# A change to a kernel

A Trainium2 kernel in raw Bass for eight cores. Each change is traced through the code before it is run; then its result is given, and at the end why.

## The inputs

From the reference program:

~~~python
kernel_name = 'mk_sandwich_d1_jaxref_1024_deebfe'
def setup_inputs(seed: int = 0):
    np.random.seed(seed)
    _w = jnp.asarray
    def _L0_attn_setup():
        import jax, jax.numpy as jnp
        import numpy as np
        NUM_HEADS = 16
        HIDDEN = 1024
        HEAD_DIM = HIDDEN // NUM_HEADS
        def _split_heads(x):
            b, s, d = x.shape
            return x.reshape(b, s, NUM_HEADS, HEAD_DIM).transpose(0, 2, 1, 3)
        key = jax.random.key(seed)
        ks = jax.random.split(key, 9)
        B, S, D = (2, 2048, HIDDEN)
        scale = 1.0 / np.sqrt(D)
        inp = {'X': jax.random.normal(ks[0], (B, S, D), dtype=jnp.float32), 'Wq': jax.random.normal(ks[1], (D, D), dtype=jnp.float32) * scale, 'bq': jnp.zeros((D,), dtype=jnp.float32), 'Wk': jax.random.normal(ks[2], (D, D), dtype=jnp.float32) * scale, 'bk': jnp.zeros((D,), dtype=jnp.float32), 'Wv': jax.random.normal(ks[3], (D, D), dtype=jnp.float32) * scale, 'bv': jnp.zeros((D,), dtype=jnp.float32), 'Wo': jax.random.normal(ks[4], (D, D), dtype=jnp.float32) * scale, 'bo': jnp.zeros((D,), dtype=jnp.float32)}
        return inp
    _L0_attn_in = _L0_attn_setup()
    def _L0_ffn_setup():
        import jax, jax.numpy as jnp
        import numpy as np
        DIM = 1024
        HIDDEN = 3072
        SCALE = 1.0 / 127.0
        def _dequant(w_int, dtype):
            return w_int.astype(dtype) * jnp.asarray(SCALE, dtype)
        key = jax.random.key(seed)
        k_x, k_g, k_u, k_d = jax.random.split(key, 4)
        x = jax.random.normal(k_x, (4, 2048, DIM), dtype=jnp.float32)
        w_gate = jax.random.randint(k_g, (HIDDEN, DIM), -127, 128, dtype=jnp.int32)
        w_up = jax.random.randint(k_u, (HIDDEN, DIM), -127, 128, dtype=jnp.int32)
        w_down = jax.random.randint(k_d, (DIM, HIDDEN), -127, 128, dtype=jnp.int32)
        return {'x': x, 'w_gate': w_gate, 'w_up': w_up, 'w_down': w_down}
    _L0_ffn_in = _L0_ffn_setup()
    _d = {
        "L0_attn_X": _L0_attn_in["X"],
        "L0_attn_Wq": _L0_attn_in["Wq"],
        "L0_attn_bq": _L0_attn_in["bq"],
        "L0_attn_Wk": _L0_attn_in["Wk"],
        "L0_attn_bk": _L0_attn_in["bk"],
        "L0_attn_Wv": _L0_attn_in["Wv"],
        "L0_attn_bv": _L0_attn_in["bv"],
        "L0_attn_Wo": _L0_attn_in["Wo"],
        "L0_attn_bo": _L0_attn_in["bo"],
        "L0_ffn_w_gate": _L0_ffn_in["w_gate"],
        "L0_ffn_w_up": _L0_ffn_in["w_up"],
        "L0_ffn_w_down": _L0_ffn_in["w_down"],
    }
    _x0 = _d["L0_attn_X"]
    _d["L0_attn_X"] = jax.random.normal(jax.random.fold_in(jax.random.key(seed), 1), (8, 2048, 1024), dtype=_x0.dtype)
    del _x0
    return _d
~~~

## The kernel

This version passes the check below. Parts that the changes do not touch are left out, as marked.

~~~python
import numpy as np
import ml_dtypes
import concourse.bass as bass
import concourse.mybir as mybir
from concourse.bass_utils import run_bass_kernel_spmd
F32 = mybir.dt.float32
BF16 = mybir.dt.bfloat16
I32 = mybir.dt.int32
AF = mybir.ActivationFunctionType
ALU = mybir.AluOpType
AX = mybir.AxisListType
S = 2048
D = 1024
FF = 3072
NJ = S // 128
NB = S // 512
ND = D // 128
NHC = FF // 128
EPS = 1e-5
EPS_F = EPS * 127.0 ** 4
QSCALE = 0.125
UNITS = []
GROUP_END = {}
GROUP_BEGIN = {}
# ... lines 25 to 34 left out
NU = len(UNITS)
PER_PAIR = NU // ND
def is_diag(u):
    return UNITS[u][2] >= 4 * UNITS[u][1]
# ... lines 39 to 110 left out
    yield ("fin", GROUP_END[NU - 1])
    left = [ev for u in sorted(due) for ev in due[u]]
    for ev in left:
        yield ev
GU_ORDER = [(hc, si) for si in range(NB) for hc in range(4)]
NPL = len(GU_ORDER)
ST_ORDER = ([(hc, pr) for hc in range(4, NHC - 2) for pr in range(2)]
            + [(hc, pr) for pr in range(2) for hc in range(NHC - 2, NHC)])
NST = len(ST_ORDER)
ST_FIRST = {}
ST_LAST = {}
PAIR_LAST = {}
for _n, (_hc, _pr) in enumerate(ST_ORDER):
    ST_FIRST.setdefault(_hc, _n)
    ST_LAST[_hc] = _n
    PAIR_LAST[_pr] = _n
NSUM = 5
WD_GROUPS = [8, 6, 8, 2]
WD_GROUP = [g for g, size in enumerate(WD_GROUPS) for _ in range(size)]
def post_walk():
    n = 0
    def wo(j):
        for h in range(2):
            for i in range(4):
                yield ("wo", j, h, i)
        yield ("lnz", j)
        yield ("lnx", j - 1)
        yield ("sq", j - 1)
    yield ("sq", 2)
    yield ("yn", 0)
    yield ("yn", 1)
    yield from wo(4)
    yield ("recip", 31)
    yield ("t2", 0)
    yield ("t2", 1)
    yield ("yn", 2)
    yield ("yn", 3)
    yield from wo(5)
    yield ("t2", 2)
    yield ("t2", 3)
    yield ("yn", 4)
    yield from wo(6)
    yield ("scale", 31)
    for j in range(7, NJ):
        yield ("t2", j - 3)
        yield ("yn", j - 2)
        yield from wo(j)
        yield ("gu", n)
        n += 1
        if j in (12, 13, 14):
            yield ("cmb", 0, j - 12)
    yield ("t2", NJ - 3)
    yield ("yn", NJ - 2)
    yield ("lnx", NJ - 1)
    yield ("sq", NJ - 1)
    yield ("gu", n)
    yield ("t2", NJ - 2)
    yield ("yn", NJ - 1)
    yield ("gu", n + 1)
    yield ("t2", NJ - 1)
    n += 2
    yield ("cmb", 0, 3)
    yield ("cmb", 0, 4)
    while n < NPL:
        yield ("gu", n)
        if NPL - n >= 2 and n >= NPL - 4:
            yield ("cmb", 1, n - (NPL - 4))
        n += 1
    yield ("cmb", 1, 3)
    yield ("cmb", 1, 4)
    for n in range(NST):
        yield ("st", n)
def full_walk():
    for ev in attention_walk():
        if ev not in (("recip", 31), ("scale", 31)):
            yield ev
    yield from post_walk()
def build_program():
    nc = bass.Bass("TRN2", target_bir_lowering=False)
    dX = nc.dram_tensor("x", [S, D], F32, kind="ExternalInput").ap()
    dWqk = nc.dram_tensor("wqk", [ND, 128, 2048], F32, kind="ExternalInput").ap()
    dWv = nc.dram_tensor("wv", [2, 128, 4096], F32, kind="ExternalInput").ap()
    dWo = nc.dram_tensor("wo", [ND, 128, 1024], F32, kind="ExternalInput").ap()
    dBq = nc.dram_tensor("bqr", [128, ND], F32, kind="ExternalInput").ap()
    dBk = nc.dram_tensor("bkr", [128, ND], F32, kind="ExternalInput").ap()
    dBv = nc.dram_tensor("bvr", [128, D], F32, kind="ExternalInput").ap()
    dBo = nc.dram_tensor("bor", [128, D], F32, kind="ExternalInput").ap()
    dWgu = nc.dram_tensor("wgu", [NHC, 128, 2048], I32, kind="ExternalInput").ap()
    dWd = nc.dram_tensor("wd", [NHC, 128, 1024], I32, kind="ExternalInput").ap()
    dCst = nc.dram_tensor("consts", [128, 640], BF16, kind="ExternalInput").ap()
    dY = nc.dram_tensor("y", [S, D], F32, kind="ExternalOutput").ap()
    dDen = nc.dram_tensor("den", [32, 2, 512], F32, kind="Internal").ap()
    dInv = nc.dram_tensor("inv", [32, 2, 512], F32, kind="Internal").ap()
    dX1 = nc.dram_tensor("x1", [S, D], F32, kind="Internal").ap()
# ... lines 205 to 214 left out
    def sbuf(name, cols, dtype, where, plus=0):
        return nc.alloc_sbuf_tensor_at(name, [128, cols], dtype, offset=at[where] + plus)
# ... lines 217 to 232 left out
    s_junk = sbuf("s_junk", 1024, BF16, "junk")
    s_small = sbuf("s_small", 624, F32, "small")
    s_x0 = sbuf("s_x0", 6144, F32, "p")
    s_h = sbuf("s_h", 49152, BF16, "v")
    s_gp = [sbuf("s_gp0", 2048, BF16, "k"), sbuf("s_gp1", 2048, BF16, "k", 4096),
            sbuf("s_gp2", 2048, BF16, "bv"), sbuf("s_gp3", 2048, BF16, "wqk", 4096)]
    s_wr = [sbuf("s_wr0", 2048, BF16, "wv"), sbuf("s_wr1", 2048, BF16, "wv", 4096),
            sbuf("s_wr2", 2048, BF16, "wqk", 8192)]
    s_wn = [sbuf("s_wn0", 1536, BF16, "q2"), sbuf("s_wn1", 1536, BF16, "q2", 3072),
            sbuf("s_wn2", 1536, BF16, "bo")]
    s_m3 = [sbuf("s_m30", 512, F32, "xn"), sbuf("s_m31", 512, F32, "bv", 2048)]
    s_m4 = [sbuf("s_m40", 512, F32, "xn", 2048), sbuf("s_m41", 512, F32, "junk")]
    s_m1 = [sbuf("s_m10", 512, F32, "bv"), sbuf("s_m11", 512, F32, "q2", 6144)]
    s_g11 = [sbuf("s_g110", 512, BF16, "xn"), sbuf("s_g111", 512, BF16, "bv", 2048)]
    s_xc = sbuf("s_xc", 12288, BF16, "p")
    s_xy = sbuf("s_xy", 4096, F32, "xt", 16384)
    s_xa = sbuf("s_xa", 4096, F32, "xt", 16384)
    s_xb = sbuf("s_xb", 8192, F32, "v", 16384)
    s_z = sbuf("s_z", 2048, F32, "q2")
    s_wdt = [sbuf("s_wd%d" % i, 1024, BF16, w, off) for i, (w, off) in enumerate(
        [("xs", 2048 * k) for k in range(8)]
        + [("xt", 2048 * k) for k in range(8)]
        + [("p", 2048 * k) for k in range(8)])]
    IDT = s_cst[:, 0:128]
    MASK2 = s_cst[:, 128:384]
    ONES = s_cst[:, 384:512]
    NEG8 = s_cst[:, 512:640]
# ... lines 260 to 274 left out
    ps = nc.alloc_psum_tensor("ps", [128, 4096], F32)
    def bank(i):
        return ps[:, 512 * i:512 * (i + 1)]
    def two(i):
        return ps[:, 512 * i:512 * (i + 2)]
# ... lines 280 to 295 left out
    m_gs = [sem("gu_raw_in%d" % i) for i in range(3)]
    m_wd = [sem("wd_in%d" % i) for i in range(len(WD_GROUPS))]
# ... lines 298 to 310 left out
    m_ve = sem("v_out")
# ... lines 312 to 323 left out
    m_sc = sem("score_pe")
# ... lines 325 to 332 left out
    m_ze = sem("z_out")
    m_x1 = sem("x1_out")
# ... lines 335 to 345 left out
    m_ws = sem("w_sum")
    m_sp = sem("product_pe")
    m_mc = sem("product_copied")
# ... lines 349 to 356 left out
    def xt(si, kc, lo, n):
        o = 4096 * si + 512 * kc + lo
        return s_xt[:, o:o + n]
    def xt_tile(j):
        return s_xt[:, 4096 * (j // 4):4096 * (j // 4 + 1)].rearrange(
            "p (c n) -> p c n", c=ND)[:, :, 128 * (j % 4):128 * (j % 4 + 1)]
    def q_at(c):
        return s_q[:, S * c:S * (c + 1)]
    def k_at(c):
        return s_k[:, S * (c % 2):S * (c % 2 + 1)]
    def v_at(j, c):
        return s_v[:, 192 * (ND * j + c):192 * (ND * j + c + 1)]
    def wqk_at(c, w):
        o = 2048 * (c % 3) + (0 if w == "q" else 1024)
        return s_wqk[:, o:o + 1024]
    def wo_at(c):
        if c < 4:
            return s_wv[:, 1024 * c:1024 * (c + 1)]
        if c < 6:
            return s_wqk[:, 4096 + 1024 * (c - 4):4096 + 1024 * (c - 3)]
        return s_wqk[:, 1024 * (c - 6):1024 * (c - 5)]
    def p_at(u):
        return s_p[:, 1024 * (u % 6):1024 * (u % 6 + 1)]
    def oab(g, i):
        o = 1024 * (g % 3) + 512 * i
        return s_oab[:, o:o + 512]
    def r_at(g):
        return s_r[:, 512 * (g % 2):512 * (g % 2 + 1)]
    def x_at(j):
        return s_xy[:, 1024 * (j % 4):1024 * (j % 4 + 1)]
    def x_blk(pr, name):
        si = 2 * pr
        if name in ("b11", "s7"):
            o = 4096 * si + (2048 if name == "s7" else 0)
        elif name in ("s6", "b22"):
            o = 4096 * (si + 1) + (2048 if name == "b22" else 0)
        else:
            o = 6144 * pr + 2048 * ("s1", "s3", "s4").index(name)
            return s_xc[:, o:o + 2048]
        return s_xt[:, o:o + 2048]
    def w_blk(hc, name):
        k = (hc - 4) % 3
        if name in ("w1", "w2", "w5"):
            o = 512 * ("w1", "w2", "w5").index(name)
            return s_wn[k][:, o:o + 512]
        o = 512 * ("a11", "w7", "w6", "a22").index(name)
        return s_wr[k][:, o:o + 512]
    def x0_at(j):
        k = j % 10
        return s_x0[:, 1024 * k:1024 * (k + 1)] if k < 6 else s_xs[:, 1024 * (k - 6):1024 * (k - 5)]
    def x2_at(j):
        if j < 4:
            return s_xs[:, 1024 * j:1024 * (j + 1)]
        if j < 8:
            return s_xa[:, 1024 * (j - 4):1024 * (j - 3)]
        return s_xb[:, 1024 * (j - 8):1024 * (j - 7)]
    def xn_at(j):
        return s_xn[:, 1024 * (j % 2):1024 * (j % 2 + 1)]
    def z_at(j):
        return s_z[:, 1024 * (j % 2):1024 * (j % 2 + 1)]
    def h_at(hc, lo, n):
        return s_h[:, S * hc + lo:S * hc + lo + n]
    def bst_at(j, h):
        return bst[:, 12 * (j % 4) + 6 * h:12 * (j % 4) + 6 * h + 6]
    def mean_at(j):
        return agg[:, 2 * (j % 4):2 * (j % 4) + 1]
    def var_at(j):
        return agg[:, 2 * (j % 4) + 1:2 * (j % 4) + 2]
    def lncell(j, i):
        return lnc[:, 16 * (j % 4) + i:16 * (j % 4) + i + 1]
    VE0 = NJ
    def pe_prog(pe):
        bank_free = {}
        n = {"qk": 0, "v": 0, "nrm": 0, "f": 0, "wo": 0, "t": 0}
        def claim(b):
            if b in bank_free:
                pe.wait_ge(*bank_free.pop(b))
        def fbank():
            return 6 + n["f"] % 2
        def v_piece(half, j, i, b):
            if i == 0:
                claim(b)
                pe.wait_ge(m_wv, 16 * (half + 1))
            for kc in (2 * i, 2 * i + 1):
                m = pe.matmul(bank(b), xt(j // 4, kc, 128 * (j % 4), 128),
                              s_wv[:, 512 * kc:512 * (kc + 1)], start=(kc == 0), stop=(kc == ND - 1))
            if i == 3:
                m.then_inc(m_vp, 1)
                n["v"] += 1
                bank_free[b] = (m_ve, n["v"])
        def qk_piece(w, c, si, i, b):
            if i == 0:
                claim(b)
                pe.wait_ge(m_wqk[c % 3], 16 * (c // 3 + 1))
            for kc in (2 * i, 2 * i + 1):
                m = pe.matmul(bank(b), wqk_at(c, w)[:, 128 * kc:128 * (kc + 1)], xt(si, kc, 0, 512),
                              start=(kc == 0), stop=(kc == ND - 1))
            if i == 3:
                m.then_inc(m_qp, 1)
                n["qk"] += 1
                bank_free[b] = (m_q0, n["qk"]) if c == 0 else (m_qe, n["qk"] - 8)
        def norms(w, c, b):
            i = 2 * c + (w == "k")
            claim(b)
            pe.wait_ge(m_sq, 7 + i if c == 0 else 4 * (i + 1))
            for si in range(NB):
                m = pe.matmul(bank(b)[32 * si:32 * (si + 1), :], ONES[:, 0:32],
                              s_q2[:, 2048 * (i % 2) + 512 * si:2048 * (i % 2) + 512 * (si + 1)],
                              start=True, stop=True, tile_position=(0, 32 * si),
                              skip_group_check=True)
            m.then_inc(m_np, 1)
            bank_free[b] = (m_nx, i + 1)
        def bound_row(c, b):
            claim(b)
            pe.wait_ge(m_nx, 2 * c + 2)
            for i in range(2):
                m = pe.matmul(bank(b)[0:1, 128 * i:128 * (i + 1)],
                              qkmb[:, 4 * (c % 2) + 2 * i:4 * (c % 2) + 2 * i + 1], IDT,
                              start=True, stop=True, skip_group_check=True)
            m.then_inc(m_tp, 1)
            bank_free[b] = (m_tx, c + 1)
        def bound_bias(c, b):
            claim(b)
            pe.wait_ge(m_be, c + 1)
            pe.matmul(bank(b)[:, 0:1], NEG8[0:1, :], rowb[:, c:c + 1], start=True, stop=True,
                      skip_group_check=True).then_inc(m_bp, 1)
            bank_free[b] = (m_nb, c + 1)
        def transposes(src, b, done):
            dst = bank(b).bitcast(BF16)
            for c in range(ND):
                m = pe.transpose(dst[:, 128 * c:128 * (c + 1)], src[:, 128 * c:128 * (c + 1)], IDT)
            m.then_inc(done, 1)
        def head_t(j):
            b = 4 + j % 2
            claim(b)
            pe.wait_ge(m_xn, j + 1)
            transposes(xn_at(j), b, m_xt)
            bank_free[b] = (m_xc, j + 1)
        def head_v(j):
            pe.wait_ge(m_xc, j + 1)
            for i in range(4):
                v_piece(0, j, i, j % 4)
        def head_qk(w, si):
            pe.wait_ge(m_xc, 4 * si + 4)
            for i in range(4):
                qk_piece(w, 0, si, i, fbank())
            n["f"] += 1
# ... lines 504 to 523 left out
        for ev in full_walk():
# ... lines 525 to 607 left out
            elif ev[0] == "gu":
                k = ev[1]
                hc, si = GU_ORDER[k]
                bg = 6 if k < 12 else 2 * (k % 4)
                pe.wait_ge(m_gu[hc], 16)
                if hc == 0:
                    pe.wait_ge(m_yc, 4 * si + 4)
                claim(bg)
                for kc in range(ND):
                    m = pe.matmul(bank(bg), s_gp[hc][:, 128 * kc:128 * (kc + 1)],
                                  xt(si, kc, 0, 512), start=(kc == 0), stop=(kc == ND - 1))
                m.then_inc(m_gp, 1)
                bank_free[bg] = (m_si, k + 1)
                claim(bg + 1)
                for kc in range(ND):
                    m = pe.matmul(bank(bg + 1), s_gp[hc][:, 1024 + 128 * kc:1024 + 128 * (kc + 1)],
                                  xt(si, kc, 0, 512), start=(kc == 0), stop=(kc == ND - 1))
                m.then_inc(m_up, 1)
                bank_free[bg + 1] = (m_h, k + 1)
            elif ev[0] == "st":
                n_ = ev[1]
                hc, pr = ST_ORDER[n_]
                b0 = 4 * (n_ % 2)
                if n_ == ST_FIRST[hc]:
                    pe.wait_ge(m_ws, NSUM * (hc - 3))
                if n_ < 2:
                    pe.wait_ge(m_xk, 5 * (n_ + 1))
# ... lines 635 to 638 left out
                def product(w, x, b, first, last):
                    for i in range(4):
                        m = pe.matmul(bank(b0 + b), w_blk(hc, w)[:, 128 * i:128 * (i + 1)],
                                      x_blk(pr, x)[:, 512 * i:512 * (i + 1)],
                                      start=(first and i == 0), stop=(last and i == 3),
                                      skip_group_check=True)
                    m.then_inc(m_sp, 1)
                product("a11", "s3", 0, True, False)
                product("a22", "s4", 1, True, False)
                product("w1", "s1", 2, True, False)
                product("w6", "s6", 3, True, True)
                pe.wait_ge(m_mc, 3 * n_ + 1)
                product("w5", "b22", 0, False, True)
                pe.wait_ge(m_mc, 3 * n_ + 2)
                product("w2", "b11", 1, False, True)
                pe.wait_ge(m_mc, 3 * n_ + 3)
                product("w7", "s7", 2, False, True)
        def down(hc, j, h):
            m = pe.matmul(bank(2 * (j % 4) + h), h_at(hc, 128 * j, 128),
                          s_wdt[hc][:, 512 * h:512 * (h + 1)],
                          start=(hc == 0), stop=(hc == NHC - 1), skip_group_check=True)
            if hc == NHC - 1:
                m.then_inc(m_dp, 1)
        pe.wait_ge(m_wd[0], 16 * WD_GROUPS[0])
        pe.wait_ge(m_hs, 2 * (NST - 1))
        for hc in range(8):
# ... lines 665 to 668 left out
        for hc in range(8):
# ... lines 670 to 672 left out
        for hc in range(8, 14):
# ... lines 674 to 689 left out
    def act_prog(act):
# ... lines 691 to 693 left out
        def qk0_out(w, si, k):
            act.wait_ge(m_qp, k + 1)
            if k == 0:
                act.wait_ge(m_bias, 32)
            dst = (q_at if w == "q" else k_at)(0)[:, 512 * si:512 * (si + 1)]
            act.activation(dst, bank(6 + k % 2), AF.Identity,
                           bias=(bq if w == "q" else bk)[:, 0:1], scale=1.0).then_inc(m_q0, 1)
# ... lines 701 to 716 left out
        def bound(c):
            act.wait_ge(m_tx, c + 1)
            act.activation(Bw[:, 16 + c:17 + c], Bw[:, 2 * c:2 * c + 1], AF.Ln, bias=0.0,
                           scale=Bw[:, 2 * c + 1:2 * c + 2]).then_inc(m_bl, 1)
            act.wait_ge(m_bl, c + 1)
            act.activation(rowb[:, c:c + 1], Bw[:, 16 + c:17 + c], AF.Exp, bias=0.0,
                           scale=0.5).then_inc(m_be, 1)
        bound(0)
        def silu11(n_):
            act.wait_ge(m_cb, 4 * n_ + 4)
            act.activation(s_g11[n_ % 2][:], s_m4[n_ % 2][:], AF.Silu, bias=0.0,
                           scale=1.0 / 127.0).then_inc(m_s11, 1)
        for ev in full_walk():
# ... lines 730 to 759 left out
            elif ev[0] == "yn":
# ... lines 761 to 766 left out
                act.activation(xn_at(j), x2_at(j), AF.Identity, bias=lncell(j, 10),
                               scale=lncell(j, 9)).then_inc(m_yn, 1)
            elif ev[0] == "t2":
                j = ev[1]
# ... lines 771 to 776 left out
            elif ev[0] == "gu":
# ... lines 778 to 782 left out
                act.activation(s_stg[:, 512 * (k % 2):512 * (k % 2 + 1)], bank(bg), AF.Silu,
                               bias=0.0, scale=1.0 / 127.0).then_inc(m_si, 1)
            elif ev[0] == "st":
                n_ = ev[1]
                b0, e = 4 * (n_ % 2), n_ % 2
                act.wait_ge(m_sp, 7 * n_ + 1)
                act.copy(s_m3[e][:], bank(b0)).then_inc(m_mc, 1)
                if n_ >= 1:
                    silu11(n_ - 1)
                act.wait_ge(m_sp, 7 * n_ + 2)
                act.copy(s_m4[e][:], bank(b0 + 1)).then_inc(m_mc, 1)
                act.wait_ge(m_sp, 7 * n_ + 3)
                act.copy(s_m1[e][:], bank(b0 + 2)).then_inc(m_mc, 1)
                act.wait_ge(m_cb, 4 * n_ + 1)
                if n_ < 2:
                    act.wait_ge(m_h, NPL)
                act.activation(s_stg[:, 512 * e:512 * (e + 1)], bank(b0), AF.Silu,
                               bias=0.0, scale=1.0 / 127.0).then_inc(m_s12, 1)
        silu11(NST - 1)
        for j in range(NJ):
            act.wait_ge(m_rs, 2 * NJ + j + 1)
            act.wait_ge(m_xr[j % 4], 16 * (j // 4 + 1))
            act.activation(x_at(j), x_at(j), AF.Identity, bias=lncell(j, 2),
                           scale=1.0).then_inc(m_tb, 1)
    def dve_prog(v):
        n = {"bs": 0, "var": 0, "qk": 0, "v": 0, "gr": 0}
        def stats(src, j, ready=None):
            for h in range(2):
                if ready is not None:
                    v.wait_ge(*ready[h])
                v.bn_stats(bst_at(j, h), src[:, 512 * h:512 * (h + 1)]).then_inc(m_bs, 1)
                n["bs"] += 1
            v.wait_ge(m_bs, n["bs"])
            v.bn_aggr(agg[:, 2 * (j % 4):2 * (j % 4) + 2],
                      bst[:, 12 * (j % 4):12 * (j % 4) + 12]).then_inc(m_var, 1)
            n["var"] += 1
        def v_out(half, j, b):
            n["v"] += 1
            v.wait_ge(m_vp, n["v"])
            dst = s_v[:, 192 * (ND * j + 4 * half):192 * (ND * j + 4 * half + 4)].rearrange(
                "p (c n) -> p c n", n=192)
            src = bank(b).rearrange("p (c i n) -> p c i n", c=4, i=2)
            bias = s_bv[:, 512 * half:512 * (half + 1)].rearrange("p (c i n) -> p c i n", c=4, i=2)
            v.tensor_tensor(dst[:, :, 0:64], src[:, :, 0, :], bias[:, :, 0, :], ALU.add)
            v.tensor_tensor(dst[:, :, 128:192], src[:, :, 1, :], bias[:, :, 1, :],
                            ALU.add).then_inc(m_ve, 1)
        def norm_max(w, c):
            i = 2 * c + (w == "k")
            v.wait_ge(m_np, i + 1)
            col = 4 * (c % 2) + 2 * (w == "k")
            v.reduce_max(qkmb[:, col:col + 1], bank(fb()), axis=AX.X).then_inc(m_nx, 1)
        def bound_max(c):
            v.wait_ge(m_tp, c + 1)
            v.reduce_max(Bw[:, 2 * c:2 * c + 2],
                         bank(fb())[0:1, 0:256].rearrange("p (i n) -> p i n", i=2),
                         axis=AX.X).then_inc(m_tx, 1)
        def bound_out(c):
            v.wait_ge(m_bp, c + 1)
            v.tensor_copy(nB[:, c:c + 1], bank(fb())[:, 0:1]).then_inc(m_nb, 1)
        fills = [8]
        def fb():
            return 6 + fills[0] % 2
        v.memset(mhalf, -0.5).then_inc(m_ones, 1)
        for t in range(NJ):
            v.wait_ge(m_xp[t % 10], 16 * (t // 10 + 1))
            if t >= 4:
                v.wait_ge(m_rs, t - 3)
            stats(x0_at(t), t)
            if t >= 3:
# ... lines 852 to 866 left out
        for ev in full_walk():
# ... lines 868 to 921 left out
            elif ev[0] == "wo":
                j, h, i = ev[1:]
                if i == 3:
                    bk_ = (6 if j < 4 else 2 * (j % 2)) + h
                    v.wait_ge(m_op, 2 * j + h + 1)
                    if j >= 2 and h == 0:
                        v.wait_ge(m_x1, j - 1)
                    if j == 0 and h == 0:
                        v.wait_ge(m_bo, 16)
                    v.tensor_tensor(z_at(j)[:, 512 * h:512 * (h + 1)], bank(bk_),
                                    s_bo[:, 512 * h:512 * (h + 1)], ALU.add).then_inc(m_ze, 1)
            elif ev[0] == "lnz":
                j = ev[1]
# ... lines 935 to 937 left out
            elif ev[0] == "lnx":
# ... lines 939 to 941 left out
                v.scalar_tensor_tensor(x2_at(j), z_at(j), lncell(j, 1), x2_at(j), ALU.mult,
                                       ALU.add).then_inc(m_x1, 1)
            elif ev[0] == "gu":
                k = ev[1]
                hc, si = GU_ORDER[k]
                bg = 6 if k < 12 else 2 * (k % 4)
                v.wait_ge(m_si, k + 1)
                v.wait_ge(m_up, k + 1)
                v.tensor_tensor(h_at(hc, 512 * si, 512), s_stg[:, 512 * (k % 2):512 * (k % 2 + 1)],
                                bank(bg + 1), ALU.mult).then_inc(m_h, 1)
            elif ev[0] == "cmb":
                pr, i = ev[1:]
                si = 2 * pr
                b11, b21 = xt(si, 0, 0, 2048), xt(si, 4, 0, 2048)
                b12, b22 = xt(si + 1, 0, 0, 2048), xt(si + 1, 4, 0, 2048)
                if i == 0:
                    v.wait_ge(m_yc, 8 * (pr + 1))
                if i == 3:
                    v.wait_ge(m_up, 8 * (pr + 1))
                    v.wait_ge(m_xk, 5 * pr + 3)
                out, a, b_, op = ((x_blk(pr, "s1"), b11, b22, ALU.add),
                                  (x_blk(pr, "s3"), b12, b22, ALU.subtract),
# ... lines 964 to 966 left out
                v.tensor_tensor(out, a, b_, op).then_inc(m_xk, 1)
            elif ev[0] == "st":
                n_ = ev[1]
                hc, pr = ST_ORDER[n_]
                b0, e, lo = 4 * (n_ % 2), n_ % 2, 1024 * pr
                if n_ == 0:
                    v.wait_ge(m_yn, NJ)
                    for i in range(NJ):
                        v.wait_ge(m_xs[i], 16)
                v.wait_ge(m_sp, 7 * n_ + 5)
                v.wait_ge(m_ps, 2 * n_ + 1)
                v.tensor_tensor(s_m4[e][:], s_m3[e][:], bank(b0), ALU.subtract).then_inc(m_cb, 1)
                v.wait_ge(m_sp, 7 * n_ + 6)
                v.wait_ge(m_ps, 2 * n_ + 2)
                v.tensor_tensor(s_m1[e][:], s_m1[e][:], bank(b0 + 1), ALU.subtract).then_inc(m_cb, 1)
                v.wait_ge(m_cb, 4 * n_ + 2)
                v.tensor_tensor(s_m1[e][:], s_m1[e][:], bank(b0 + 3), ALU.add).then_inc(m_cb, 1)
                v.wait_ge(m_sp, 7 * n_ + 7)
                v.tensor_tensor(s_m4[e][:], s_m4[e][:], bank(b0 + 2), ALU.add).then_inc(m_cb, 1)
                v.wait_ge(m_s12, n_ + 1)
                v.wait_ge(m_cb, 4 * n_ + 3)
                v.tensor_tensor(h_at(hc, lo + 512, 512), s_stg[:, 512 * e:512 * (e + 1)], s_m1[e][:],
                                ALU.mult).then_inc(m_hs, 1)
                v.wait_ge(m_s11, n_ + 1)
                v.tensor_tensor(h_at(hc, lo, 512), s_g11[e][:], bank(b0 + 1), ALU.mult).then_inc(m_hs, 1)
        for j in range(NJ):
            if j >= 4:
                v.wait_ge(m_tb, j - 3)
            stats(two(2 * (j % 4)), j, [(m_dp, 2 * j + 1), (m_dp, 2 * j + 2)])
            v.wait_ge(m_tb, j + 1)
            v.scalar_tensor_tensor(x_at(j), two(2 * (j % 4)), lncell(j, 1), x_at(j), ALU.mult,
                                   ALU.add).then_inc(m_y, 1)
    def pool_prog(g):
        n = {"st": 0, "qk": 0, "wd": 0}
        def step(i):
            n["st"] += 1
            i.then_inc(m_pst, 1)
            g.wait_ge(m_pst, n["st"])
        def rsigma(j, out, var, mean, eps, shift, done, extra=None):
            step(g.tensor_scalar(lncell(j, 0), var, eps, None, ALU.add))
            step(g.tensor_tensor(out, lncell(j, 0), mhalf, ALU.pow))
            i = g.tensor_scalar(shift, mean, out, -1.0, ALU.mult, ALU.mult)
            if extra is not None:
                step(i)
                i = g.tensor_tensor(shift, shift, extra, ALU.add)
            i.then_inc(done, 1)
        def square(w, c, si, first):
            i = 2 * c + (w == "k")
            n["qk"] += 1
            if c == 0:
                g.wait_ge(m_q0, n["qk"])
            else:
                g.wait_ge(m_qe, n["qk"] - 8)
            if i >= 2 and first:
                g.wait_ge(m_np, i - 1)
            src = (q_at if w == "q" else k_at)(c)[:, 512 * si:512 * (si + 1)]
            g.tensor_mul(s_q2[:, 2048 * (i % 2) + 512 * si:2048 * (i % 2) + 512 * (si + 1)],
                         src, src).then_inc(m_sq, 1)
        def wqk_load(c):
            if c >= 3:
                g.wait_ge(m_qp, 8 * (c - 2))
            g.dma_start(s_wqk[:, 2048 * (c % 3):2048 * (c % 3 + 1)], dWqk[c]).then_inc(m_wqk[c % 3], 16)
        def x_again(j):
            g.dma_start(x2_at(j), dX[128 * j:128 * (j + 1), :]).then_inc(m_x2[j], 16)
        def gu_load(hc):
            g.dma_start(s_gp[hc][:], dWgu[hc]).then_inc(m_gu[hc], 16)
        def raw_load(hc):
            k = (hc - 4) % 3
            g.dma_start(s_wr[k][:], dWgu[hc]).then_inc(m_gs[k], 16)
        def w_sums(hc, which):
            k = (hc - 4) % 3
            a11, a12 = s_wr[k][:, 0:512], s_wr[k][:, 512:1024]
            a21, a22 = s_wr[k][:, 1024:1536], s_wr[k][:, 1536:2048]
            for i in which:
                if i == 0:
                    g.wait_ge(m_gs[k], 16 * ((hc - 4) // 3 + 1))
                if i == 3:
                    g.wait_ge(m_ws, NSUM * (hc - 4) + 3)
                out, a, b, op = ((w_blk(hc, "w1"), a11, a22, ALU.add),
                                 (w_blk(hc, "w2"), a21, a22, ALU.add),
                                 (w_blk(hc, "w5"), a11, a12, ALU.add),
                                 (w_blk(hc, "w6"), a21, a11, ALU.subtract),
                                 (w_blk(hc, "w7"), a12, a22, ALU.subtract))[i]
                g.tensor_tensor(out, a, b, op).then_inc(m_ws, 1)
        def wd_load():
            g.dma_start(s_wdt[n["wd"]][:], dWd[n["wd"]]).then_inc(m_wd[WD_GROUP[n["wd"]]], 16)
            n["wd"] += 1
        g.dma_start(s_wv[:], dWv[0]).then_inc(m_wv, 16)
        wqk_load(0)
        g.wait_ge(m_ones, 1)
# ... lines 1057 to 1073 left out
        for ev in full_walk():
# ... lines 1075 to 1092 left out
            elif ev[0] == "lnz":
# ... lines 1094 to 1099 left out
                g.tensor_tensor(lncell(j, 8), ca[:, j:j + 1], mx1[:, j:j + 1],
                                ALU.subtract).then_inc(m_nm, 1)
            elif ev[0] == "sq":
                j = ev[1]
                g.wait_ge(m_sqs, j + 1)
                step(g.tensor_scalar(lncell(j, 12), lncell(j, 11), 1.0 / D, EPS, ALU.mult, ALU.add))
                step(g.tensor_tensor(lncell(j, 9), lncell(j, 12), mhalf, ALU.pow))
                g.tensor_tensor(lncell(j, 10), lncell(j, 8), lncell(j, 9), ALU.mult).then_inc(m_rb, 1)
            elif ev == ("scale", 27):
                g.wait_ge(m_qp, 8 * ND)
                g.wait_ge(m_vp, 2 * NJ)
                for j in range(8):
                    x_again(j)
                g.wait_ge(m_ve, 2 * NJ)
                gu_load(2)
                gu_load(3)
                g.wait_ge(m_sc, PER_PAIR * (ND - 1))
                gu_load(0)
            elif ev[0] == "lnx" and 4 <= ev[1] < NJ - 6:
                x_again(ev[1] + 6)
            elif ev == ("recip", 31):
                g.wait_ge(m_sc, NU)
                gu_load(1)
                g.wait_ge(m_av, NU)
                x_again(8)
                x_again(9)
            elif ev[0] == "gu":
                k = ev[1]
                if k == 3:
                    g.wait_ge(m_yn, 4)
                    for i in range(4):
                        g.wait_ge(m_xs[i], 16)
                if 3 <= k < 7:
                    wd_load()
                    wd_load()
                if k == 10:
                    g.wait_ge(m_op, 2 * NJ)
                    raw_load(4)
                    raw_load(5)
                    raw_load(6)
                if k == 12:
                    g.wait_ge(m_x1, NJ)
                    g.wait_ge(m_ze, 2 * NJ)
                    w_sums(4, range(5))
                if k == 13:
                    w_sums(5, range(5))
                if k == 14:
                    w_sums(6, range(5))
            elif ev[0] == "st":
                n_ = ev[1]
                hc, pr = ST_ORDER[n_]
                e = n_ % 2
                g.wait_ge(m_mc, 3 * n_ + 2)
                g.tensor_tensor(s_m3[e][:], s_m3[e][:], s_m4[e][:], ALU.add).then_inc(m_ps, 1)
                g.wait_ge(m_mc, 3 * n_ + 3)
                g.wait_ge(m_ps, 2 * n_ + 1)
                g.tensor_tensor(s_m1[e][:], s_m1[e][:], s_m3[e][:], ALU.add).then_inc(m_ps, 1)
                if n_ == ST_FIRST[hc] and 5 <= hc and hc + 2 < NHC:
                    g.wait_ge(m_sp, 7 * (ST_LAST[hc - 1] + 1))
                    raw_load(hc + 2)
                if n_ == ST_FIRST[hc] + 1 and 5 <= hc and hc + 2 < NHC:
                    w_sums(hc + 2, (0, 1, 2))
                if n_ == ST_FIRST[hc] and 6 <= hc and hc + 1 < NHC:
                    w_sums(hc + 1, (3, 4))
                if n_ == PAIR_LAST[0] + 1:
                    g.wait_ge(m_sp, 7 * (PAIR_LAST[0] + 1))
                    for _ in range(WD_GROUPS[1]):
                        wd_load()
                if n_ == PAIR_LAST[0] + 2:
                    for _ in range(WD_GROUPS[2]):
                        wd_load()
        g.wait_ge(m_sp, 7 * NST)
        for _ in range(WD_GROUPS[3]):
            wd_load()
# ... lines 1174 to 1179 left out
    def sp_prog(sp):
        for j in range(NJ):
            if j == 3:
                sp.wait_ge(m_wv, 16)
            if j >= 10:
                sp.wait_ge(m_xn, j - 9)
            sp.dma_start(x0_at(j), dX[128 * j:128 * (j + 1), :]).then_inc(m_xp[j % 10], 16)
            if j == 2:
                sp.dma_start(s_bv[:], dBv).then_inc(m_bv, 16)
        sp.dma_start(s_bo[:], dBo).then_inc(m_bo, 16)
        def x1_store(j):
            sp.wait_ge(m_x1, j + 1)
            sp.dma_start(dX1[128 * j:128 * (j + 1), :], x2_at(j)).then_inc(m_xs[j], 16)
        def spread(g):
            sp.wait_ge(m_oa, g + 1)
            sp.dma_start(dDen[g, 0:1, :], oab(g, 0)[64:65, :]).then_inc(m_den[g % 3], 16)
            sp.wait_ge(m_ob, g + 1)
            sp.dma_start(dDen[g, 1:2, :], oab(g, 1)[0:1, :]).then_inc(m_den[g % 3], 16)
            sp.wait_ge(m_den[g % 3], 32 * (g // 3 + 1))
            if g >= 2:
                sp.wait_ge(m_rc, g - 1)
            sp.dma_start(tden[:, 8 * (g % 2):8 * (g % 2) + 8],
                         dDen[g].rearrange("i (p f) -> (i p) f", f=8)).then_inc(m_dt[g % 2], 16)
        def gather(g):
            sp.wait_ge(m_rc, g + 1)
            sp.dma_start(dInv[g].rearrange("i (p f) -> (i p) f", f=8),
                         tinv[:, 8 * (g % 2):8 * (g % 2) + 8]).then_inc(m_is[g % 2], 16)
            sp.wait_ge(m_is[g % 2], 16 * (g // 2 + 1))
            if g >= 2:
                sp.wait_ge(m_on, 2 * (g - 1))
            for i in range(2):
                sp.dma_start(r_at(g)[64 * i:64 * i + 64, :],
                             dInv[g, i:i + 1, :].partition_broadcast(64)).then_inc(m_ib[g % 2], 16)
        for ev in full_walk():
# ... lines 1214 to 1220 left out
                    x1_store(ev[1] - 4)
        def x1_again(j):
            sp.wait_ge(m_xs[j], 16)
            if j >= 4:
                sp.wait_ge(m_yo[j % 4], 16 * (j // 4))
            sp.dma_start(x_at(j), dX1[128 * j:128 * (j + 1), :]).then_inc(m_xr[j % 4], 16)
        sp.wait_ge(m_sp, 7 * NST)
        for j in range(4):
            x1_again(j)
        for j in range(NJ):
            sp.wait_ge(m_y, j + 1)
            sp.dma_start(dY[128 * j:128 * (j + 1), :], x_at(j)).then_inc(m_yo[j % 4], 16)
            if j >= 1 and j + 3 < NJ:
                x1_again(j + 3)
        for i in range(4):
            sp.wait_ge(m_yo[i], 64)
    DIAG_NO = {}
    for u in range(NU):
        if is_diag(u):
            DIAG_NO[u] = len(DIAG_NO) + 1
    G_LAST = {g: u for u, g in GROUP_END.items()}
# ... lines 1242 to 1248 left out
def kernel(L0_attn_X, L0_attn_Wq, L0_attn_bq, L0_attn_Wk, L0_attn_bk,
# ... lines 1250 to 1252 left out
    X = np.ascontiguousarray(np.asarray(L0_attn_X, dtype=f32))
    def by_pair(w):
        return np.asarray(w, f32).reshape(ND, 128, ND, 128).transpose(2, 1, 0, 3).reshape(ND, 128, 1024)
    wqk = np.ascontiguousarray(np.concatenate([by_pair(L0_attn_Wq), by_pair(L0_attn_Wk)], axis=2))
    wv = np.ascontiguousarray(np.asarray(L0_attn_Wv, f32).reshape(ND, 128, 2, 512)
                              .transpose(2, 1, 0, 3).reshape(2, 128, 4096))
    wo = np.ascontiguousarray(np.asarray(L0_attn_Wo, f32).reshape(ND, 128, 1024))
    bqr = np.ascontiguousarray(np.asarray(L0_attn_bq, f32).reshape(ND, 128).T)
    bkr = np.ascontiguousarray(np.asarray(L0_attn_bk, f32).reshape(ND, 128).T)
    bvr = np.ascontiguousarray(np.broadcast_to(np.asarray(L0_attn_bv, f32)[None, :], (128, D)))
    bor = np.ascontiguousarray(np.broadcast_to(np.asarray(L0_attn_bo, f32)[None, :], (128, D)))
    def by_hidden(w):
        return np.asarray(w, np.int32).reshape(NHC, 128, ND, 128).transpose(0, 3, 2, 1).reshape(NHC, 128, 1024)
    wgu = np.ascontiguousarray(np.concatenate([by_hidden(L0_ffn_w_gate), by_hidden(L0_ffn_w_up)], axis=2))
    wd = np.ascontiguousarray(np.asarray(L0_ffn_w_down, np.int32).T.reshape(NHC, 128, D))
    consts = np.zeros((128, 640), dtype=ml_dtypes.bfloat16)
    consts[:, 0:128] = np.eye(128, dtype=f32)
    keep = np.triu(np.ones((128, 128), f32))
    consts[:, 128:256] = keep
    consts[:, 256:384] = keep
# ... lines 1273 to 1282 left out
~~~

## The check

Each version is built for the chip and then run in the instruction-level simulator with its race detector on. The run must end, and the outputs must be finite and agree with the reference within bounds. A version can fail by a data race, a semaphore race, a deadlock, NaN or inf, wrong values, a read of memory that it has not written, or a refusal by the build. The simulator fills memory that was never written with NaN and refuses most reads of bytes that still belong to an earlier tile.

## Change 1, to the kernel above

~~~diff
--- before.py
+++ after.py
@@ -114,8 +114,8 @@
         yield ev
 GU_ORDER = [(hc, si) for si in range(NB) for hc in range(4)]
 NPL = len(GU_ORDER)
-ST_ORDER = ([(hc, pr) for hc in range(4, NHC - 2) for pr in range(2)]
-            + [(hc, pr) for pr in range(2) for hc in range(NHC - 2, NHC)])
+ST_ORDER = ([(hc, pr) for hc in range(4, NHC - 3) for pr in range(2)]
+            + [(hc, pr) for pr in range(2) for hc in range(NHC - 3, NHC)])
 NST = len(ST_ORDER)
 ST_FIRST = {}
 ST_LAST = {}
@@ -124,7 +124,7 @@
     ST_FIRST.setdefault(_hc, _n)
     ST_LAST[_hc] = _n
     PAIR_LAST[_pr] = _n
-NSUM = 5
+NSUM = 3
 WD_GROUPS = [8, 6, 8, 2]
 WD_GROUP = [g for g, size in enumerate(WD_GROUPS) for _ in range(size)]
 def post_walk():
@@ -236,7 +236,7 @@
     s_h = sbuf("s_h", 49152, BF16, "v")
     s_gp = [sbuf("s_gp0", 2048, BF16, "k"), sbuf("s_gp1", 2048, BF16, "k", 4096),
             sbuf("s_gp2", 2048, BF16, "bv"), sbuf("s_gp3", 2048, BF16, "wqk", 4096)]
-    s_wr = [sbuf("s_wr0", 2048, BF16, "wv"), sbuf("s_wr1", 2048, BF16, "wv", 4096),
+    s_wr = [sbuf("s_wr0", 2048, BF16, "xs"), sbuf("s_wr1", 2048, BF16, "xs", 4096),
             sbuf("s_wr2", 2048, BF16, "wqk", 8192)]
     s_wn = [sbuf("s_wn0", 1536, BF16, "q2"), sbuf("s_wn1", 1536, BF16, "q2", 3072),
             sbuf("s_wn2", 1536, BF16, "bo")]
@@ -250,7 +250,7 @@
     s_xb = sbuf("s_xb", 8192, F32, "v", 16384)
     s_z = sbuf("s_z", 2048, F32, "q2")
     s_wdt = [sbuf("s_wd%d" % i, 1024, BF16, w, off) for i, (w, off) in enumerate(
-        [("xs", 2048 * k) for k in range(8)]
+        [("xs", 8192 + 2048 * k) for k in range(4)] + [("wv", 2048 * k) for k in range(4)]
         + [("xt", 2048 * k) for k in range(8)]
         + [("p", 2048 * k) for k in range(8)])]
     IDT = s_cst[:, 0:128]
@@ -394,12 +394,15 @@
             o = 6144 * pr + 2048 * ("s1", "s3", "s4").index(name)
             return s_xc[:, o:o + 2048]
         return s_xt[:, o:o + 2048]
+    def gp_at(hc, which, kc):
+        o = (0, 1024)[kc // 4] if which == "gate" else (1536, 512)[kc // 4]
+        return s_gp[hc][:, o + 128 * (kc % 4):o + 128 * (kc % 4 + 1)]
     def w_blk(hc, name):
         k = (hc - 4) % 3
-        if name in ("w1", "w2", "w5"):
-            o = 512 * ("w1", "w2", "w5").index(name)
+        if name in ("w5", "w2", "w1"):
+            o = 512 * ("w5", "w2", "w1").index(name)
             return s_wn[k][:, o:o + 512]
-        o = 512 * ("a11", "w7", "w6", "a22").index(name)
+        o = 512 * ("a11", "a22", "w7", "w6").index(name)
         return s_wr[k][:, o:o + 512]
     def x0_at(j):
         k = j % 10
@@ -614,13 +617,13 @@
                     pe.wait_ge(m_yc, 4 * si + 4)
                 claim(bg)
                 for kc in range(ND):
-                    m = pe.matmul(bank(bg), s_gp[hc][:, 128 * kc:128 * (kc + 1)],
+                    m = pe.matmul(bank(bg), gp_at(hc, "gate", kc),
                                   xt(si, kc, 0, 512), start=(kc == 0), stop=(kc == ND - 1))
                 m.then_inc(m_gp, 1)
                 bank_free[bg] = (m_si, k + 1)
                 claim(bg + 1)
                 for kc in range(ND):
-                    m = pe.matmul(bank(bg + 1), s_gp[hc][:, 1024 + 128 * kc:1024 + 128 * (kc + 1)],
+                    m = pe.matmul(bank(bg + 1), gp_at(hc, "up", kc),
                                   xt(si, kc, 0, 512), start=(kc == 0), stop=(kc == ND - 1))
                 m.then_inc(m_up, 1)
                 bank_free[bg + 1] = (m_h, k + 1)
@@ -787,10 +790,10 @@
                 b0, e = 4 * (n_ % 2), n_ % 2
                 act.wait_ge(m_sp, 7 * n_ + 1)
                 act.copy(s_m3[e][:], bank(b0)).then_inc(m_mc, 1)
+                act.wait_ge(m_sp, 7 * n_ + 2)
+                act.copy(s_m4[e][:], bank(b0 + 1)).then_inc(m_mc, 1)
                 if n_ >= 1:
                     silu11(n_ - 1)
-                act.wait_ge(m_sp, 7 * n_ + 2)
-                act.copy(s_m4[e][:], bank(b0 + 1)).then_inc(m_mc, 1)
                 act.wait_ge(m_sp, 7 * n_ + 3)
                 act.copy(s_m1[e][:], bank(b0 + 2)).then_inc(m_mc, 1)
                 act.wait_ge(m_cb, 4 * n_ + 1)
@@ -842,6 +845,19 @@
         fills = [8]
         def fb():
             return 6 + fills[0] % 2
+        def w_sums(hc):
+            k = (hc - 4) % 3
+            v.wait_ge(m_gs[k], 16 * ((hc - 4) // 3 + 1))
+            v.tensor_tensor(s_wn[k][:, 0:1024], s_wr[k][:, 0:1024], s_wr[k][:, 1024:2048],
+                            ALU.add).then_inc(m_ws, 1)
+            v.tensor_tensor(s_wn[k][:, 1024:1536], s_wr[k][:, 0:512], s_wr[k][:, 512:1024],
+                            ALU.add).then_inc(m_ws, 1)
+        def w_differences(hc):
+            k = (hc - 4) % 3
+            v.wait_ge(m_ws, NSUM * (hc - 4) + 2)
+            v.tensor_tensor(s_wr[k][:, 1024:1536], s_wr[k][:, 1024:1536], s_wr[k][:, 512:1024], ALU.subtract)
+            v.tensor_tensor(s_wr[k][:, 1536:2048], s_wr[k][:, 1536:2048], s_wr[k][:, 0:512],
+                            ALU.subtract).then_inc(m_ws, 1)
         v.memset(mhalf, -0.5).then_inc(m_ones, 1)
         for t in range(NJ):
             v.wait_ge(m_xp[t % 10], 16 * (t // 10 + 1))
@@ -949,6 +965,12 @@
                 v.wait_ge(m_up, k + 1)
                 v.tensor_tensor(h_at(hc, 512 * si, 512), s_stg[:, 512 * (k % 2):512 * (k % 2 + 1)],
                                 bank(bg + 1), ALU.mult).then_inc(m_h, 1)
+                if k == 11:
+                    w_sums(4)
+                    w_differences(4)
+                if k == 15:
+                    w_sums(5)
+                    w_differences(5)
             elif ev[0] == "cmb":
                 pr, i = ev[1:]
                 si = 2 * pr
@@ -970,6 +992,8 @@
                 hc, pr = ST_ORDER[n_]
                 b0, e, lo = 4 * (n_ % 2), n_ % 2, 1024 * pr
                 if n_ == 0:
+                    w_sums(6)
+                    w_differences(6)
                     v.wait_ge(m_yn, NJ)
                     for i in range(NJ):
                         v.wait_ge(m_xs[i], 16)
@@ -987,6 +1011,10 @@
                 v.wait_ge(m_cb, 4 * n_ + 3)
                 v.tensor_tensor(h_at(hc, lo + 512, 512), s_stg[:, 512 * e:512 * (e + 1)], s_m1[e][:],
                                 ALU.mult).then_inc(m_hs, 1)
+                if n_ == ST_FIRST[hc] + 1 and 5 <= hc and hc + 2 < NHC:
+                    w_sums(hc + 2)
+                if n_ == ST_FIRST[hc] and 6 <= hc and hc + 1 < NHC:
+                    w_differences(hc + 1)
                 v.wait_ge(m_s11, n_ + 1)
                 v.tensor_tensor(h_at(hc, lo, 512), s_g11[e][:], bank(b0 + 1), ALU.mult).then_inc(m_hs, 1)
         for j in range(NJ):
@@ -1033,21 +1061,6 @@
         def raw_load(hc):
             k = (hc - 4) % 3
             g.dma_start(s_wr[k][:], dWgu[hc]).then_inc(m_gs[k], 16)
-        def w_sums(hc, which):
-            k = (hc - 4) % 3
-            a11, a12 = s_wr[k][:, 0:512], s_wr[k][:, 512:1024]
-            a21, a22 = s_wr[k][:, 1024:1536], s_wr[k][:, 1536:2048]
-            for i in which:
-                if i == 0:
-                    g.wait_ge(m_gs[k], 16 * ((hc - 4) // 3 + 1))
-                if i == 3:
-                    g.wait_ge(m_ws, NSUM * (hc - 4) + 3)
-                out, a, b, op = ((w_blk(hc, "w1"), a11, a22, ALU.add),
-                                 (w_blk(hc, "w2"), a21, a22, ALU.add),
-                                 (w_blk(hc, "w5"), a11, a12, ALU.add),
-                                 (w_blk(hc, "w6"), a21, a11, ALU.subtract),
-                                 (w_blk(hc, "w7"), a12, a22, ALU.subtract))[i]
-                g.tensor_tensor(out, a, b, op).then_inc(m_ws, 1)
         def wd_load():
             g.dma_start(s_wdt[n["wd"]][:], dWd[n["wd"]]).then_inc(m_wd[WD_GROUP[n["wd"]]], 16)
             n["wd"] += 1
@@ -1105,16 +1118,19 @@
                 step(g.tensor_scalar(lncell(j, 12), lncell(j, 11), 1.0 / D, EPS, ALU.mult, ALU.add))
                 step(g.tensor_tensor(lncell(j, 9), lncell(j, 12), mhalf, ALU.pow))
                 g.tensor_tensor(lncell(j, 10), lncell(j, 8), lncell(j, 9), ALU.mult).then_inc(m_rb, 1)
+            elif ev == ("scale", 22):
+                g.wait_ge(m_ve, 2 * NJ)
+                gu_load(2)
+            elif ev == ("scale", 28):
+                gu_load(3)
+            elif ev == ("scale", 29):
+                g.wait_ge(m_sc, PER_PAIR * (ND - 1))
+                gu_load(0)
             elif ev == ("scale", 27):
                 g.wait_ge(m_qp, 8 * ND)
                 g.wait_ge(m_vp, 2 * NJ)
                 for j in range(8):
                     x_again(j)
-                g.wait_ge(m_ve, 2 * NJ)
-                gu_load(2)
-                gu_load(3)
-                g.wait_ge(m_sc, PER_PAIR * (ND - 1))
-                gu_load(0)
             elif ev[0] == "lnx" and 4 <= ev[1] < NJ - 6:
                 x_again(ev[1] + 6)
             elif ev == ("recip", 31):
@@ -1129,22 +1145,19 @@
                     g.wait_ge(m_yn, 4)
                     for i in range(4):
                         g.wait_ge(m_xs[i], 16)
-                if 3 <= k < 7:
-                    wd_load()
+                    raw_load(4)
+                if k == 4:
+                    raw_load(5)
+                if k in (5, 6, 7, 8):
                     wd_load()
                 if k == 10:
                     g.wait_ge(m_op, 2 * NJ)
-                    raw_load(4)
-                    raw_load(5)
                     raw_load(6)
-                if k == 12:
-                    g.wait_ge(m_x1, NJ)
-                    g.wait_ge(m_ze, 2 * NJ)
-                    w_sums(4, range(5))
-                if k == 13:
-                    w_sums(5, range(5))
-                if k == 14:
-                    w_sums(6, range(5))
+                    wd_load()
+                    wd_load()
+                if k == 11:
+                    wd_load()
+                    wd_load()
             elif ev[0] == "st":
                 n_ = ev[1]
                 hc, pr = ST_ORDER[n_]
@@ -1157,10 +1170,6 @@
                 if n_ == ST_FIRST[hc] and 5 <= hc and hc + 2 < NHC:
                     g.wait_ge(m_sp, 7 * (ST_LAST[hc - 1] + 1))
                     raw_load(hc + 2)
-                if n_ == ST_FIRST[hc] + 1 and 5 <= hc and hc + 2 < NHC:
-                    w_sums(hc + 2, (0, 1, 2))
-                if n_ == ST_FIRST[hc] and 6 <= hc and hc + 1 < NHC:
-                    w_sums(hc + 1, (3, 4))
                 if n_ == PAIR_LAST[0] + 1:
                     g.wait_ge(m_sp, 7 * (PAIR_LAST[0] + 1))
                     for _ in range(WD_GROUPS[1]):
@@ -1224,7 +1233,7 @@
             if j >= 4:
                 sp.wait_ge(m_yo[j % 4], 16 * (j // 4))
             sp.dma_start(x_at(j), dX1[128 * j:128 * (j + 1), :]).then_inc(m_xr[j % 4], 16)
-        sp.wait_ge(m_sp, 7 * NST)
+        sp.wait_ge(m_wd[2], 16 * WD_GROUPS[2])
         for j in range(4):
             x1_again(j)
         for j in range(NJ):
@@ -1263,7 +1272,9 @@
     bor = np.ascontiguousarray(np.broadcast_to(np.asarray(L0_attn_bo, f32)[None, :], (128, D)))
     def by_hidden(w):
         return np.asarray(w, np.int32).reshape(NHC, 128, ND, 128).transpose(0, 3, 2, 1).reshape(NHC, 128, 1024)
-    wgu = np.ascontiguousarray(np.concatenate([by_hidden(L0_ffn_w_gate), by_hidden(L0_ffn_w_up)], axis=2))
+    wg, wu = by_hidden(L0_ffn_w_gate), by_hidden(L0_ffn_w_up)
+    wgu = np.ascontiguousarray(np.concatenate([wg[:, :, :512], wu[:, :, 512:], wg[:, :, 512:], wu[:, :, :512]],
+                                              axis=2))
     wd = np.ascontiguousarray(np.asarray(L0_ffn_w_down, np.int32).T.reshape(NHC, 128, D))
     consts = np.zeros((128, 640), dtype=ml_dtypes.bfloat16)
     consts[:, 0:128] = np.eye(128, dtype=f32)
~~~

### Trace

1. The hunks in order.
   - `ST_ORDER`: the tail grows from two chunks to three (`NHC - 3`).
   - `NSUM`: 5 becomes 3, which changes the `m_ws` targets.
   - `s_wr[0]`, `s_wr[1]`: moved from "wv" to "xs" bytes 0 and 4096.
   - `s_wdt`: tiles 0-3 at "xs" from 8192, tiles 4-7 at "wv".
   - `gp_at`, `w_blk`: a new block order inside `s_gp`, `s_wr`, `s_wn`.
   - PE "gu": uses `gp_at`.
   - ACT "st": `silu11(n_ - 1)` moves behind the copy to `s_m4`.
   - DVE: new `w_sums`, `w_differences`, called at gu 11, gu 15, st 0 and inside the st loop.
   - Pool: its own `w_sums` goes, `gu_load` moves to other "scale" events, and `raw_load` and `wd_load` are rescheduled.
   - SP: the wait before `x1_again` becomes `m_wd[2]`.
   - Host: `wgu` is reordered.

2. `ST_ORDER`. NHC = 24. The first part is hc 4..20, two entries each, n = 0..33. The tail is (21,0) n=34, (22,0) n=35, (23,0) n=36, (21,1) n=37, (22,1) n=38, (23,1) n=39. NST stays 40. `ST_FIRST[20]`=32, `[21]`=34, `[22]`=35, `[23]`=36; `ST_LAST[20]`=33; `PAIR_LAST[0]`=36. Before the change hc=21 was in the paired part, with n=34 and n=35 both hc 21. Whether code keyed on `ST_FIRST[hc] + 1` still works is taken up in step 7.

3. Layout. The host now writes gate 0-3, up 4-7, gate 4-7, up 0-3, that is a11, a22, a12, a21.
   - `gp_at`: gate kc<4 at 0, kc>=4 at 1024; up kc<4 at 1536, kc>=4 at 512. All four match.
   - `w_sums`: `s_wr[0:1024] + s_wr[1024:2048]` gives a11+a12 = w5 and a22+a21 = w2, and the second add gives a11+a22 = w1. `w_blk` reads w5, w2, w1 at 0, 512, 1024.
   - `w_differences`: columns 1024.. become a12-a22 = w7, and 1536.. become a21-a11 = w6.
   The values agree with the old formulas. All operands are bf16 in SBUF over the same 128 partitions, so they are legal for the Vector engine.

4. Moved buffers. `x2_at(0..3)` fills "xs" 0..16383.
   - `raw_load(4)` at k=3 follows `g.wait_ge(m_yn, 4)` and the four `m_xs[i]` waits, so readers of those rows have ended; `raw_load(5)` follows in Pool order.
   - `wd_load` runs once at k=5..8 (tiles 0-3, "xs" 8192..16383), then twice at k=10 and k=11 (tiles 4-7 in "wv"). The k=10 pair follows `g.wait_ge(m_op, 2 * NJ)`, so the `wo_at(c<4)` reads are over.
   - That is 8 loads, as `WD_GROUPS[0]` asks. Bytes do not overlap: `s_wr` 0..8191, tiles 8192..16383.

5. Waits that left with Pool's `w_sums`: `m_x1 >= NJ`, `m_ze >= 2*NJ`, `m_gs`, and the `m_ws` wait ahead of the differences. The new writer of `s_wn[0]` ("q2" 0..3071, which holds `s_z`) is DVE at gu 11. Both the `m_ze` and `m_x1` instructions are on DVE itself, and `lnx` 15 comes before gu 9 in `post_walk`, so its reads of `z` are issued before the write, and DVE's `m_si` wait at gu 9, which ACT meets only after its `sq` 15, likely covers them. Other readers of `z` are in omitted DVE lines, the `lnz` stats; nothing printed shows one still open. `m_gs` is waited for inside the new function.

6. ACT and the "scale" events. At st n, `silu11(n - 1)` uses buffers of index 1-e while the copy writes `s_m4[e]`, so they do not meet. Moving the copy earlier needs only `m_sp` 7n+2, which PE posts without ACT's silu. For `gu_load(2)` at ("scale", 22), `m_ve >= 2*NJ` is waited first; `gu_load(3)` at 28 follows the `m_qp` wait at 27; `gu_load(0)` keeps its `m_sc` wait. `attention_walk` is partly left out, so the exact position of V fills is not visible. Group 22 belongs to a pair that needs the second V half already, which speaks against a cycle there.

7. The stream of `m_ws`, 3 increments per chunk (two from sums, one from differences). DVE does sums and differences for 4, 5, 6 by st 0: count 9.
   - First trip: n=3 is hc 5, `ST_FIRST[5]+1`=3, so `w_sums(7)` brings 11. n=4 is `ST_FIRST[6]`, `w_differences(7)` waits for 3*3+2 = 11, met, count 12. PE at hc 7 wants `NSUM * 4` = 12.
   - Middle trip: n=17 is hc 12, `ST_FIRST[12]`=16, so `w_sums(14)`; at n=18 differences(14) wait for 3*10+2=32, met from 30+2.
   - Late: n=33 is hc 20, `ST_FIRST[20]+1`=33, so `w_sums(22)`; the count through chunk 21 was 54, now 56. n=34 is hc 21 and `ST_FIRST[21]`, so `w_differences(22)` waits for 3*18+2=56, met, count 57.
   - Who does `w_sums(23)`? It needs hc = 21 and `n_ == ST_FIRST[hc] + 1`, that is n=35. But `ST_ORDER[35]` is (22,0), and for hc 22 the test asks n=36 and also hc+2 = 24 < 24, which is false. The other entry of hc 21 is n=37, not 35. So `w_sums(23)` is never emitted. Does some other call cover chunk 23? The calls outside the loop take 4, 5 and 6 only. None does.

8. The consequence. At n=35, hc=22, the line `if n_ == ST_FIRST[hc] and 6 <= hc and hc + 1 < NHC: w_differences(hc + 1)` holds (23 < 24). It issues `v.wait_ge(m_ws, NSUM * (hc - 4) + 2)` with hc=23: 3*19+2 = 59. `m_ws` stands at 57, and its only increments are in these two DVE functions, so none can come from another engine. DVE waits in its own queue for ever. PE at n=36 also wants `NSUM * (23 - 3)` = 60. ACT and Pool then starve on `m_sp` and `m_mc`. Each wait in between, such as `raw_load(23)` at n=34 on `7 * (33 + 1)`, is satisfiable, so the run does reach this point.

9. SP. `sp.wait_ge(m_wd[2], 128)` replaces `m_sp >= 7*NST`. Group 2 is issued at n=38, while st 39 still reads `x_blk(1, ...)` in "xt" from byte 16384, where `x_at` lies. DMA completion there is not ordered with PE's last products, so this is a second fault, a data race. Pool cannot reach n=38 because PE stops at n=36, so those writes are never issued in this run.

10. Weighing: the layouts, moved buffers and load counts close. The missing `w_sums(23)` is certain on every schedule and comes before the unordered `x1_again` writes. The forecast is a hang with DVE waiting for `m_ws` 59 at 57.

Verdict before the run: it deadlocks (chance of passing: 2 in 100).

### Result

The version deadlocked.

~~~text
DeadlockException: Deadlock detected!
simulate(): machine quiescent with 5 timeline(s) still parked — deadlock:
  Core 0: DVE waits for an instruction of its own.
  Core 0: DVE is stuck at I-10246 (EventSemaphore, just before kernel.py:858): w_sum (Sem230) is 57 and must be >= 59. DVE I-10248 (TensorTensor, kernel.py:859) would add 1, but comes 2 instructions after this wait, on the same engine.
  Core 0: PE is stuck at I-5530 (EventSemaphore, just before kernel.py:644): w_sum (Sem230) is 57 and must be >= 60. DVE I-10248 (TensorTensor, kernel.py:859) would add 1, but comes 2 instructions after I-10246, where DVE is stuck. What has yet to be added would bring it only to 58.
  Core 0: ACT is stuck at I-8214 (EventSemaphore, just before kernel.py:792): product_pe (Sem231) is 252 and must be >= 253. PE I-5535 (Matmult, kernel.py:644) would add 1, but comes 5 instructions after I-5530, where PE is stuck; 27 more instructions would add to it.
  Core 0: SP is stuck at I-11914 (EventSemaphore, just before kernel.py:1235): wd_in2 (Sem175) is 0 and must be >= 128. PL I-11287 (DMACopy, kernel.py:1065) would add 16, but comes 22 instructions after I-11265, where PL is stuck; 7 more instructions would add to it.
  Core 0: PL is stuck at I-11265 (EventSemaphore, just before kernel.py:1166): product_copied (Sem232) is 108 and must be >= 110. ACT I-8215 (TensorCopy, kernel.py:792) would add 1, but comes 1 instruction after I-8214, where ACT is stuck; 11 more instructions would add to it.
~~~

## Trying a fix

Steps 7 and 8 found it: DVE stands at w_sum 57 of 59 before w_differences(23), since w_sums(23) is never emitted; PE wants 60. The sums must key on the preceding entry's chunk. Step 9's race needs SP to wait for m_sp as well.

~~~diff
--- before.py
+++ after.py
@@ -1012,6 +1012,7 @@
                 v.tensor_tensor(h_at(hc, lo + 512, 512), s_stg[:, 512 * e:512 * (e + 1)], s_m1[e][:],
                                 ALU.mult).then_inc(m_hs, 1)
-                if n_ == ST_FIRST[hc] + 1 and 5 <= hc and hc + 2 < NHC:
-                    w_sums(hc + 2)
+                before = ST_ORDER[n_ - 1][0]
+                if n_ == ST_FIRST[before] + 1 and 5 <= before and before + 2 < NHC:
+                    w_sums(before + 2)
                 if n_ == ST_FIRST[hc] and 6 <= hc and hc + 1 < NHC:
                     w_differences(hc + 1)
@@ -1235,4 +1236,5 @@
             sp.dma_start(x_at(j), dX1[128 * j:128 * (j + 1), :]).then_inc(m_xr[j % 4], 16)
         sp.wait_ge(m_wd[2], 16 * WD_GROUPS[2])
+        sp.wait_ge(m_sp, 7 * NST)
         for j in range(4):
             x1_again(j)
~~~

At n=35 the preceding chunk is 21, so w_sums(23) raises m_ws from 57 to 59 and w_differences(23) gives 60 for PE. The paired entries keep their calls, and n=0 and n=36 add none. raw_load(23), issued at n=34, brings m_gs[1] to 112. SP now waits for all 280 products before x_at is overwritten. The remaining risk is a hidden race over the moved buffers or in lines left out; the printed waits close, so passing is likely. Chance of passing: 87 in 100.

The patched version passed the check.

The passing run confirms that `w_sums(23)` now precedes its differences and that the counts close. The patch cures the hang, though the patched version was not run on a chip. The `m_sp` wait for step 9's race had no run of its own. It gives up the overlap of the first `x1_again` loads with pair 1's last products, while the `m_wd[2]` wait of the change stays.

## Why change 1 failed

No entry of the new order emits `w_sums(23)`, so `w_differences(23)` waits for a count of 59 that nothing can bring. The message shows that the one increment still to come stands behind that wait on the same engine and would bring `m_ws` only to 58. Before the change, entries 34 and 35 of `ST_ORDER` were both chunk 21, which kept the guard on `ST_FIRST[hc] + 1` true. A chip would hang too: the Trainium skill's page on debugging hangs lists unsatisfiable semaphore waits as a cause.

The trace in hindsight. The forecast was right, and steps 7 and 8 decided it. Their counts and the stop before entry 36's products match the message.

Step 9's second fault also holds in the code, but the failing run never reached it, since SP was still parked before `x1_again`. The patched version closes it by adding `sp.wait_ge(m_sp, 7 * NST)` behind the `m_wd[2]` wait. No run tested that line alone.

Step 5 (other readers of `z`) and step 6 (positions of the "scale" events) rested in part on left-out code. The patched version keeps those edits and passed, which settles them for the simulator only.

To carry over. When a change reorders a schedule list, list which entry issues each producer call whose guard ties a chunk to a neighbouring entry, and count its semaphore up to the last chunk.
